# A change to a kernel

A Trainium2 kernel in raw Bass for eight cores. Each change is traced through the code before it is run; then its result is given, and at the end why.

## The inputs

From the reference program:

~~~python
kernel_name = 'mk_decoder_postln_d2_seqx_r8_7922b2'
~~~

The reference program's inputs, by name, type and shape, before any split over the cores:

~~~text
x: float32 [4, 256, 256]
itok_BxS_13_99985: int32 [4, 256]
ctx_2048: float32 [4, 256, 256]
pos_BxS2: int32 [4, 256]
itok_BxS_4096_4607: int32 [4, 256]
L0_attn_W_in: float32 [256, 1024]
L0_attn_conv_w: float32 [512, 1, 3]
L0_attn_conv_b: float32 [512]
L0_attn_W_x: float32 [512, 160]
L0_attn_W_dt: float32 [128, 512]
L0_attn_b_dt: float32 [512]
L0_attn_A_log: float32 [512, 16]
L0_attn_D: float32 [512]
L0_attn_W_out: float32 [512, 256]
L0_ffn_in_gamma: float32 [256]
L0_ffn_in_beta: float32 [256]
L0_ffn_agg_w: float32 [256, 256]
L0_ffn_agg_b: float32 [256]
L0_ffn_pn_gamma: float32 [256]
L0_ffn_pn_beta: float32 [256]
L0_ffn_d1_w: float32 [256, 1024]
L0_ffn_d1_b: float32 [1024]
L0_ffn_d2_w: float32 [1024, 256]
L0_ffn_d2_b: float32 [256]
L0_ffn_bc_w: float32 [256, 256]
L0_ffn_bc_b: float32 [256]
L0_ffn_gate_w: float32 [256, 256]
L0_ffn_gate_b: float32 [256]
L0_ffn_out_gamma: float32 [256]
L0_ffn_out_beta: float32 [256]
L1_attn_in_proj_w: float32 [10304, 256]
L1_attn_conv_w: float32 [6144, 1, 4]
L1_attn_conv_b: float32 [6144]
L1_attn_dt_bias: float32 [64]
L1_attn_A_log: float32 [64]
L1_attn_D: float32 [64]
L1_attn_norm_w: float32 [4096]
L1_attn_out_proj_w: float32 [256, 4096]
L1_xattn_Wq: float32 [2048, 256]
L1_xattn_Wk: float32 [512, 256]
L1_xattn_Wv: float32 [512, 256]
L1_xattn_Wo: float32 [256, 2048]
L1_xattn_q_norm_w: float32 [128]
L1_xattn_k_norm_w: float32 [128]
L1_ffn_router_weight: float32 [8, 256]
L1_ffn_gate_up_proj: float32 [8, 352, 256]
L1_ffn_down_proj: float32 [8, 256, 176]
L1_ffn_sh_gate_w: float32 [704, 256]
L1_ffn_sh_up_w: float32 [704, 256]
L1_ffn_sh_down_w: float32 [256, 704]
L1_ffn_shared_gate_w: float32 [1, 256]
~~~

## The kernel

This version passes the check below. Parts that the changes do not touch are left out, as marked.

~~~python
from contextlib import ExitStack
import numpy as np
import concourse.bass as bass
from concourse import mybir
F32 = mybir.dt.float32
F32R = mybir.dt.float32r
BF16 = mybir.dt.bfloat16
I32 = mybir.dt.int32
U32 = mybir.dt.uint32
ALU = mybir.AluOpType
ACT = mybir.ActivationFunctionType
AX = mybir.AxisListType
P = 128
CORES = 8
BATCH, SEQ, DM = 4, 256, 256
PAIR = CORES // BATCH
TOK = SEQ
# ... lines 18 to 23 stand in the diff
SI = SH * SP
QH, KVH, HD = 16, 4, 128
REP = QH // KVH
NE, IM, ISH = 8, 176, 704
FH = 1024
K_STEPS = 4
# ... lines 30 to 46 left out
class Link:
    def __init__(self, eng, sem):
        self.eng, self.sem, self.n = eng, sem, 0
    def mark(self, ins):
        self.n = self.n + 1
        return ins.then_inc(self.sem, 1)
    def wait(self, but=0):
        self.eng.wait_ge(self.sem, self.n - but)
    def __call__(self, ins):
        self.mark(ins)
        self.wait()
# ... lines 58 to 61 left out
def rsqrt_seed(v, link, out, half, sign=1):
    magic = 0x5F3759DF - (1 << 22) - (1 << 31 if sign < 0 else 0)
    link(v.tensor_scalar(out.bitcast(I32), half.bitcast(I32), -0.5, float(magic), ALU.mult, ALU.add))
def half_of(v, half, var, eps, scale=1.0):
    return v.tensor_scalar(half, var, 0.5 * scale, 0.5 * eps, ALU.mult, ALU.add)
def rsqrt_on_vector(v, link, out, var, tmp, eps, scale=1.0):
# ... lines 68 to 73 stand in the diff
    rsqrt_seed(v, link, out, half, sign=-1)
    for _ in range(NEWTON):
        for c in each:
            link.wait(but=n - 1)
            link.mark(v.scalar_tensor_tensor(out=part[:, c], in0=out[:, c], scalar=half[:, c], in1=out[:, c], op0=ALU.mult, op1=ALU.mult))
        for c in each:
            link.wait(but=n - 1)
            link.mark(v.scalar_tensor_tensor(out=out[:, c], in0=part[:, c], scalar=1.5, in1=out[:, c], op0=ALU.subtract, op1=ALU.mult))
    link.wait()
def rsqrt_wide(v, link, out, half, tmp):
    part, _ = tmp
# ... lines 85 to 87 left out
        link(v.scalar_tensor_tensor(out=part, in0=part, scalar=-1.0, in1=half, op0=ALU.mult, op1=ALU.mult))
        link(v.scalar_tensor_tensor(out=out, in0=part, scalar=1.5, in1=out, op0=ALU.add, op1=ALU.mult))
def rsqrt_through_psum(v, link, out, half, part):
    rsqrt_seed(v, link, out, half)
    for _ in range(NEWTON):
        link(v.scalar_tensor_tensor(out=part, in0=half, scalar=-1.0, in1=out, op0=ALU.mult, op1=ALU.mult))
        link(v.tensor_tensor(part, part, out, ALU.mult))
        link(v.scalar_tensor_tensor(out=out, in0=part, scalar=1.5, in1=out, op0=ALU.add, op1=ALU.mult))
# ... lines 96 to 107 left out
class Shared:
    def __init__(self, nc, ctx, out):
        sb = lambda name, shape, dt=F32: ctx.enter_context(nc.sbuf_tensor(name, shape, dt))
        self.nc, self.ctx, self.out = nc, ctx, out
        self.stored = self.sem("stored")
        self.all = Tokens(sb, "x", NT, parts=True)
        self.own = Tokens(sb, "own", 1, parts=False)
        self.ahead_loaded = {stage: self.sem(f"ahead_{stage}") for stage in Ahead.STAGES}
        self.half = sb("half", [P, PAIR])
# ... lines 117 to 125 left out
        self.half_ident_made = self.sem("half_ident_made")
        self.stats = sb("stats", [P, NT, 6])
# ... lines 128 to 134 stand in the diff
    def bring_in(self, act, function):
        act.activation(self.looked_at[:, self.looks:self.looks + 1], self.ones[:, 0:1], function)
        self.looks = self.looks + 1
# ... lines 138 to 140 left out
    def tmp(self, n, parts=P):
        return [self.rs_tmp[0:parts, k, 0:n] for k in range(2)]
class PostNorm:
    def __init__(self, sh, tag, x, banks, order=(0, 1)):
        self.sh, self.x, self.banks, self.order = sh, x, banks, order[0:x.n]
# ... lines 146 to 151 stand in the diff
    def add_up(self, v, link, t):
        tok, sh = self.x.tok, self.sh
# ... lines 154 to 160 stand in the diff
    def split(self, v):
        for t in range(self.x.n):
            part = (slice(None), slice(None), slice(t * P, (t + 1) * P))
# ... lines 164 to 167 left out
    def vector(self, v, add=None, one_by_one=False):
        sh, tok, n = self.sh, self.x.tok, self.x.n
        link = Link(v, self.link)
        if one_by_one:
            for t in self.order:
                self.add_up(v, link, t)
        else:
            for t in range(n):
                v.wait_ge(self.y_ready, t + 1)
                link.mark(add(t) if add else v.tensor_tensor(tok[:, t, :], tok[:, t, :], sh.psum[:, self.banks[t], 0:DM], ALU.add))
            for t in range(n):
# ... lines 179 to 188 stand in the diff
        pe.wait_ge(self.y_ready, self.x.n)
        self.sh.keep_clock(pe, spare, busy[0])
# ... lines 191 to 193 left out
    def turn(self, pe, t):
        pe.wait_ge(self.normed, self.order.index(t) + 1)
# ... lines 196 to 199 left out
    def wait_feat(self, eng):
        eng.wait_ge(self.x_feat_ready, self.x.n)
# ... lines 202 to 207 stand in the diff
        act.wait_ge(self.turned, self.order.index(t) + 1)
        act.activation(self.x.feat[:, :, t * P:(t + 1) * P],
                       self.sh.psum[:, self.banks[t], 0:DM].rearrange("p (c n) -> p c n", c=KC),
                       ACT.Copy).then_inc(self.x_feat_ready, 1)
# ... lines 212 to 223 left out
def stage_mamba(nc, sh, io):
    with ExitStack() as ctx:
        def sb(name, shape, dt=F32):
            return ctx.enter_context(nc.sbuf_tensor(name, shape, dt))
# ... lines 228 to 243 left out
        s = sh.sem
# ... lines 245 to 253 left out
            "dt_mm", "dt_positive", "abs_made", "log_done", "dt_ready", "dtu_ready"))
        b_loaded = [s(f"m_b_loaded{i}") for i in range(MS // PIECE)]
# ... lines 256 to 261 stand in the diff
        first_made, rest_made, second_made, third_made = (s("m_" + n) for n in (
            "first_made", "rest_made", "second_made", "third_made"))
        sh.kv_hi_made, ctx_hi_made, ctx_lo_made = (s("m_" + n) for n in ("kv_hi_made", "ctx_hi_made", "ctx_lo_made"))
# ... lines 265 to 267 left out
        norm = PostNorm(sh, "m", sh.all, banks=(0, 1))
        psum = sh.psum
# ... lines 270 to 323 left out
            sh.thought.load(sp, io)
        @block.gpsimd
# ... lines 326 to 331 stand in the diff
            def take_first(q):
                w, piece = piece_at(q)
# ... lines 334 to 337 left out
            def read_far_out(n):
# ... lines 339 to 342 left out
                else:
                    pool.wait_ge(summed, FAR[j - 1] + 1)
# ... lines 345 to 360 left out
        def split_late(pool):
            hi, lo = sh.attention.ctx_parts
            sh.experts.wait(pool)
# ... lines 364 to 370 left out
        sh.split_late = split_late
        @block.tensor
        def _(pe):
# ... lines 374 to 412 left out
            for n in range(MS):
# ... lines 414 to 416 left out
                for h, part in enumerate(HALVES):
# ... lines 418 to 426 left out
                    elif h == 1:
                        mm.then_inc(summed, 1)
# ... lines 429 to 438 left out
            for t in range(NT):
                for k in range(MC // 2, MC):
                    mm = output(k, t)
                mm.then_inc(norm.y_ready, 1)
# ... lines 443 to 448 left out
        def _(act):
# ... lines 450 to 452 left out
            def step(m, exists):
                if exists(0):
                    act.wait_ge(proj_done, m + 1)
                    act.activation(acc[:, m, :], psum[:, m, 0:TOK], ACT.Identity, bias=small[:, col["conv_b"]][:, m:m + 1],
                                   scale=small[:, col["conv_w"]][:, 3 * m + 1:3 * m + 2]).then_inc(acc_made, 1)
# ... lines 458 to 462 left out
            act.activation(flat_a, small[:, col["a_log"]], ACT.Exp).then_inc(a_ready, 1)
# ... lines 464 to 467 left out
            for h, part in enumerate(HALVES):
                for m in range(part.start, part.stop):
                    act.wait_ge(dt_mm, m + 1)
                    act.activation(soft[:, m, :], psum[:, m, 0:TOK], ACT.Abs,
                                   bias=small[:, col["b_dt"]][:, m:m + 1]).then_inc(abs_made, 1)
                act.wait_ge(abs_made, part.stop)
                act.activation(soft[:, part, :], soft[:, part, :], ACT.Exp, scale=-1.0).then_inc(ln_ready, 1)
            for h, part in enumerate(HALVES):
                act.wait_ge(ln_ready, h + 1)
                act.activation(soft[:, part, :], soft[:, part, :], ACT.Ln, bias=1.0).then_inc(log_done, 1)
# ... lines 478 to 485 left out
            for n in range(MS):
# ... lines 487 to 495 left out
                if n == 0:
                    sh.thought_up.wait(act)
                if n == SUMS_FROM:
                    sh.thought_down.wait(act)
# ... lines 500 to 509 left out
                act.activation(gate[:, part, :], gate[:, part, :], ACT.Silu).then_inc(gate_done, 1)
            for q in range(PARTED, 2 * PARTED):
# ... lines 512 to 517 stand in the diff
            link = Link(v, v_link)
            w = small[:, col["conv_w"]]
            v.wait_ge(small_loaded, 16)
# ... lines 521 to 527 left out
            sh.thought_small.wait(v)
# ... lines 529 to 551 left out
            flat = lambda tile, slot: tile[:, slot, :, :].rearrange("p m n -> p (m n)")
# ... lines 553 to 563 left out
            def read_out(n):
# ... lines 565 to 567 left out
                if k >= 2:
                    v.wait_ge(summed, near[k - 2] + 1)
                for tiles in [slice(0, MC)] if n < MS - 1 else HALVES:
                    shape = [P, tiles.stop - tiles.start, TOK]
                    v.tensor_tensor(read[:, k % 2, tiles, :], state[:, n % SLOTS, tiles, :],
                                    psum[:, C + k % 2, 0:TOK].unsqueeze(1).broadcast_to(shape), ALU.mult).then_inc(read_ready, 1)
# ... lines 574 to 586 left out
            v.tensor_scalar(th.d2_mean[:, :], th.d2_mean[:, :], 1.0 / DM, None, ALU.mult).then_inc(means_made, 1)
# ... lines 588 to 590 left out
        sh.came = norm
        return block
ROPE = HD // 2
KT = 2 * SEQ // P
NS = KT + REP
NTAB = KT + 1
# ... lines 597 to 602 left out
class Rope:
# ... lines 604 to 607 left out
    def scratch(self, sh, sb):
# ... lines 609 to 614 left out
        self.reduced, self.looked_up, self.minus_made, self.made, self.quarter_made, self.folded = (sh.sem("r_" + n) for n in (
            "reduced", "looked_up", "minus_made", "made", "quarter_made", "folded"))
    def angles(self, v, link):
        arg, pos_f = self.arg, self.pos_f
        shape = [P, NTAB, ROPE]
        self.group.wait(v)
# ... lines 621 to 632 left out
        link(v.scalar_tensor_tensor(out=rem[:, :, :], in0=self.cyc[:, :, :], scalar=-(PI_1, PI_2, PI_3)[part],
                                    in1=(rem if part else self.arg)[:, :, :], op0=ALU.mult, op1=ALU.add))
# ... lines 635 to 660 left out
class Ahead:
    STAGES = ("positions", "ids", "thought_small", "thought_up", "thought_down", "experts", "thought", "attention_split", "ssd_d", "ssd", "attention", "moe")
    def __init__(self, sh, stage, ctx, side=None):
        self.nc, self.ctx, self.side, self.loaded, self.loads = sh.nc, ctx, side, sh.ahead_loaded[stage], []
    def plain(self, name, shape, dt=F32):
        return self.ctx.enter_context(self.nc.sbuf_tensor(name, shape, dt, side=self.side))
    def tile(self, source, shape, spread=False, dt=F32):
# ... lines 668 to 675 left out
    def wait(self, eng):
        eng.wait_ge(self.loaded, 16 * len(self.loads))
# ... lines 678 to 707 left out
    sh.thought_small = Ahead(sh, "thought_small", ctx, side="right")
# ... lines 709 to 713 left out
    sh.ctx_feat, sh.ctx_own = w.tile("ctx_feat", [P, KC, BATCH, SEQ]), w.tile("ctx_own", [P, KC, SEQ])
# ... lines 715 to 724 left out
    late.ctx_val, late.ms = late.plain("a_ctx_val", [P, KVH, NT, HD]), late.plain("a_ms", [P, KVH, NS])
# ... lines 726 to 739 left out
    w.agg_w, w.bc_w, w.gate_w = (w.tile("f_" + n, [P, KC, DM]) for n in ("agg_w", "bc_w", "gate_w"))
# ... lines 741 to 749 left out
class Triple:
    def __init__(self, group, name, raw, k, n):
        self.n = k * n
        flat = lambda t: t[:, :, :].rearrange("p k n -> p (k n)")
        tiles = [group.plain(f"{name}_part{i}", [P, k, n], BF16) for i in range(3)]
        self.rest = flat(raw)
        self.tiles, self.parts = tiles, [flat(t) for t in tiles]
# ... lines 757 to 779 left out
def stage_token_experts(nc, sh, io):
    FC = SEQ // P
    sh.attention_late = ahead_attention(sh, sh.ctx)
    sh.half_ident = sh.ctx.enter_context(nc.sbuf_tensor("half_ident", [P, PAIR, P], F32))
    sh.ssd_ctx = ExitStack()
    sh.ssd = ahead_ssd(sh, sh.ssd_ctx)
    with ExitStack() as ctx:
        def sb(name, shape, dt=F32):
            return ctx.enter_context(nc.sbuf_tensor(name, shape, dt))
# ... lines 789 to 792 left out
        s = sh.sem
        own_ready, v_link = s("e_own_ready"), s("e_v_link")
        came = sh.came
# ... lines 796 to 798 left out
        norm = PostNorm(sh, "e", sh.all, banks=(6, 7), order=(1, 0))
        psum, ctxw = sh.psum, sh.ctx_feat
        steps = [(e, f) for e in range(NEX) for f in range(FC)]
        BANKS, BIAS = 5, th.BIAS
        block = Programs()
        @block.sync
        def _(sp):
            came.wait_feat(sp)
# ... lines 807 to 809 left out
        def _(pool):
            came.wait_feat(pool)
            sh.rope.quarter_turn(pool)
            ssd_constants(pool, sh.ssd, tri, const)
            shape = [P, PAIR, P]
            pool.tensor_tensor(sh.half_ident[:, :, :], sh.ident[:, :].unsqueeze(1).broadcast_to(shape),
                               sh.half[:, :].unsqueeze(2).broadcast_to(shape), ALU.mult).then_inc(sh.half_ident_made, 1)
# ... lines 817 to 819 left out
        def _(pe):
            sh.experts.wait(pe)
# ... lines 822 to 829 left out
            for t in norm.order:
                for j in range(NEX * FC):
                    if t == norm.order[0]:
                        pe.wait_ge(hid_done, j + 1)
                    mm = pe.matmul(psum[:, 6 + t, 0:DM], hid[:, j, t * P:(t + 1) * P], ctxw[:, j % FC, j // FC, :],
                                   start=j == 0, stop=j == NEX * FC - 1)
                mm.then_inc(norm.y_ready, 1)
            norm.turn(pe, norm.order[0])
        @block.scalar
        def _(act):
            for j in range(len(steps)):
# ... lines 841 to 847 stand in the diff
            rope = sh.rope
            wide = lambda e: mask[:, e, :].unsqueeze(1).broadcast_to([P, KC, TOK])
            came.wait_feat(v)
# ... lines 851 to 863 left out
            total = psum[:, BIAS, 3 * FH // P:3 * FH // P + 1]
            link.mark(v.scalar_tensor_tensor(out=th.d2_bias[:, :], in0=total.broadcast_to([P, KC]), scalar=-1.0 / DM,
                                             in1=th.small[:, th.col["d2_b"]], op0=ALU.mult, op1=ALU.add))
            link.mark(v.tensor_scalar(th.d2_bias_mean[:, :], total, 1.0 / DM, None, ALU.mult))
            link(v.tensor_reduce(th.d1_bias[:, :], triples(psum, BIAS, FH // P), AX.X, ALU.add))
# ... lines 869 to 875 stand in the diff
        return block
def stage_thought(nc, sh, io):
    HC = FH // P
    with sh.thought_ctx as ctx:
        def sb(name, shape, dt=F32):
            return ctx.enter_context(nc.sbuf_tensor(name, shape, dt))
        a, x, came = sh.thought, sh.all, sh.came
# ... lines 883 to 885 left out
        cen, sq, u, biased = (sb("f_" + n, [P, KC]) for n in ("cen", "sq", "u", "biased"))
        last_and_beta = sb("f_last_and_beta", [P, KC, 2])
        u_rest, u_parts = sb("f_u_rest", [P, KC]), sb("f_u_parts", [P, KC, 3], BF16)
        sq_sum, thought_sum, mean, dot = (sb("f_" + n, [P, 1]) for n in ("sq_sum", "thought_sum", "mean", "dot"))
        two_rs = sb("f_rs", [P, 2])
        rs, other_rs = two_rs[:, 0:1], two_rs[:, 1:2]
        agg_bias, down = sb("f_agg_bias", [P, KC]), sb("f_down", [P, KC])
        pre, hid, hid_rest, dots = (sb("f_" + n, [P, HC]) for n in ("pre", "hid", "hid_rest", "dots"))
        hid_parts = sb("f_hid_parts", [P, HC, 3], BF16)
        s = sh.sem
        v_link = s("f_v_link")
        u_ready, sq_ready, thought_summed, pre_ready, hid_ready, dot_ready, thought_ready = (s("f_" + n) for n in (
# ... lines 898 to 903 stand in the diff
        norm = PostNorm(sh, "f", x, banks=(0, 1))
        psum = sh.psum
        last = x.feat[:, :, SEQ - 1]
        SUM, UP, DOWN, MEAN, GATE, BC, X_BETA = 0, 1, 2, 3, 4, 5, 7
        total, step_mean = psum[:, SUM, 0:1], psum[:, MEAN, 0:1]
# ... lines 909 to 911 left out
        def _(pe):
# ... lines 913 to 928 left out
            a.wait(pe)
            pe.wait_ge(came.x_feat_ready, 1)
            sums(total, last).then_inc(summed, 1)
            pe.wait_ge(sq_ready, 1)
            sums(total, sq_sum[:, :]).then_inc(summed, 1)
# ... lines 934 to 940 left out
            sums(total, thought_sum[:, :]).then_inc(summed, 1)
            came.turn(pe, came.order[1])
            for i in range(K_STEPS):
                pe.wait_ge(sq_ready, i + 2)
                sums(total, sq_sum[:, :]).then_inc(summed, 1)
                pe.wait_ge(u_ready, i + 2)
                column_product(pe, triples(psum, UP, HC), a.d1, u_parts, HC, KC).then_inc(up_mm, 1)
                if i == 0:
                    came.wait_feat(pe)
# ... lines 950 to 957 left out
            for k in range(KC):
                mm = pe.matmul(psum[:, BC, 0:DM], thought[:, k:k + 1].broadcast_to([P, P]), a.bc_w[:, k, :],
                               start=False, stop=k == KC - 1, skip_group_check=True)
            mm.then_inc(bc_mm, 1)
            for part in range(2 * NT):
                add_beta(part)
# ... lines 964 to 977 stand in the diff
            link = Link(v, v_link)
            vec = lambda name: small[:, col[name]]
            minus_mean = lambda out, src: v.scalar_tensor_tensor(out=out, in0=total.broadcast_to([P, KC]), scalar=-1.0 / DM,
                                                                 in1=src, op0=ALU.mult, op1=ALU.add)
            def squares():
# ... lines 983 to 990 stand in the diff
            link(minus_mean(cen[:, :], last))
            squares()
            v.tensor_tensor(last_and_beta[:, :, 0], cen[:, :], vec("in_g"), ALU.mult)
# ... lines 994 to 1003 stand in the diff
                                   op0=ALU.mult, op1=ALU.add, accum_out=thought_sum[:, :]).then_inc(thought_summed, 1)
            came.normalise(v, other, other_rs)
            v.wait_ge(summed, 3)
            link.mark(v.tensor_scalar(mean[:, :], total, 1.0 / DM, None, ALU.mult))
            link(minus_mean(cen[:, :], thought[:, :]))
            for i in range(K_STEPS):
# ... lines 1010 to 1035 left out
            for t in range(NT):
                link.mark(v.tensor_tensor(mixed[:, t, :], gate[:, t, :], psum[:, BC, 0:DM], ALU.mult))
            for t in range(NT):
                link.wait(but=1)
                link.mark(v.tensor_tensor(mixed[:, t, :], mixed[:, t, :], x.tok[:, t, :], ALU.add))
            for t in range(NT):
# ... lines 1042 to 1054 stand in the diff
            norm.vector(v, add=lambda t: v.scalar_tensor_tensor(out=x.tok[:, t, :], in0=mixed[:, t, :], scalar=sh.rstd[:, t:t + 1],
                                                                in1=psum[:, X_BETA, t * DM:(t + 1) * DM], op0=ALU.mult, op1=ALU.add))
        sh.came = norm
# ... lines 1058 to 1066 left out
def read_kv(act, sh, bank, sq, first, g, val, done):
# ... lines 1068 to 1070 left out
    act.activation(val[:, g, :, :], kv_tiles(sh, bank)[:, :, HD:2 * HD], ACT.Copy).then_inc(done, 1)
class ContextKV:
    BANK = 0
    def __init__(self, sh, scratch):
        self.sh, self.sq = sh, scratch.rearrange("p (g t n) -> p g t n", g=KVH, t=NT)
        self.mm, self.read = sh.sem("a_ctx_mm"), sh.sem("a_ctx_read")
# ... lines 1077 to 1084 left out
QUAD = P // CS
# ... lines 1086 to 1097 left out
RING_IN, RING_OUT = 2, 3
# ... lines 1099 to 1120 left out
def stage_ssd(nc, sh, io):
    with sh.ssd_ctx as ctx:
        def sb(name, shape, dt=F32):
            return ctx.enter_context(nc.sbuf_tensor(name, shape, dt))
# ... lines 1125 to 1140 left out
        rs = sb("s_rs", [P, NT])
        cum_eye = sb("s_cum_eye", [P, BATCH_ROUNDS, NT, HR, CS])
        cum_dram = nc.dram_tensor("s_cum_dram", [NBATCH, NT, QUAD, CS * HB], F32, kind="Internal").ap()
        s = sh.sem
# ... lines 1145 to 1161 left out
        norm = PostNorm(sh, "h", x, banks=(4, 5))
        context = sh.context = ContextKV(sh, cum_rows[:, 0].rearrange("p t n h -> p (t n h)"))
        psum = sh.psum
        X0, Z, HT, Y0, OUT, BC = 0, 2, 3, 4, 6, 7
        bank = lambda b: psum[:, b, :].rearrange("p (a n) -> p a n", a=2)
        flat = lambda ap: ap.rearrange("p a n -> p (a n)")
# ... lines 1168 to 1189 left out
        def _(sp):
            def load_in(i, which):
                if i >= NPAIR:
                    return
                q, last = i % RING_IN, i - RING_IN
# ... lines 1195 to 1239 left out
        def _(pe):
# ... lines 1241 to 1335 left out
            def step(i, exists):
# ... lines 1337 to 1362 left out
            k.wait(pe)
# ... lines 1364 to 1372 left out
        def _(act):
            link = Link(act, a_link)
            def last_tap(dst, b, rows, done):
                for f, row in enumerate(rows):
                    w = k.conv[:, row, :]
                    act.activation(dst[:, f, :], bank(b)[:, f, :], ACT.Identity, bias=w[:, SK:SK + 1],
                                   scale=w[:, SK - 1:SK]).then_inc(done, 1)
# ... lines 1380 to 1389 left out
            def bc_silu(r):
                act.wait_ge(bc_conv, r + 1)
                act.activation(flat(bc[:, r % 2]), flat(bc[:, r % 2]), ACT.Silu).then_inc(bc_done, 1)
            def exponentials(first, count):
                act.wait_ge(seg_done, first + count)
                slots = seg[:, first % BATCH_ROUNDS:first % BATCH_ROUNDS + count].rearrange("p r a t h n -> p (r a t h n)")
                act.activation(slots, slots, ACT.Exp).then_inc(exp_done, count)
# ... lines 1397 to 1403 left out
            def step(i, exists):
# ... lines 1405 to 1408 left out
                if exists(1):
# ... lines 1410 to 1412 left out
                    act.activation(flat(hid[:, (i - 1) % 2]), psum[:, HT, :], ACT.Copy).then_inc(hid_done, 1)
# ... lines 1414 to 1417 left out
                    for f in range(2):
                        act.activation(w_out[:, q, f, :], w_out[:, q, f, :], ACT.Copy,
                                       scale=k.norm_w[:, 2 * (i - 1) + f:2 * (i - 1) + f + 1]).then_inc(w_scaled, 1)
                if exists(2):
                    act.wait_ge(yg_done, i - 1)
                    if i >= 4:
# ... lines 1424 to 1430 stand in the diff
                            exponentials(r, 1)
                    act.wait_ge(conv, i + 1)
                    act.activation(flat(acc[:, i % 2]), flat(acc[:, i % 2]), ACT.Silu).then_inc(u_done, 1)
# ... lines 1434 to 1436 left out
                    act.activation(flat(gate[:, i % 2]), psum[:, Z, :], ACT.Silu).then_inc(gate_done, 1)
# ... lines 1438 to 1445 left out
            k.wait(act)
# ... lines 1447 to 1449 left out
            act.activation(dt_f[:, :], psum[0:SH, BC, 0:TOK], ACT.Identity, bias=k.head[:, 0:1]).then_inc(dt_biased, 1)
# ... lines 1451 to 1453 left out
            act.activation(a_f[:, :], a_f[:, :], ACT.Ln, bias=1.0).then_inc(log_done, 1)
# ... lines 1455 to 1467 left out
        def _(pool):
            link = Link(pool, p_link)
            def spread_d(c):
                part = slice(c * SH // QUAD, (c + 1) * SH // QUAD)
                shape = [P, SH // QUAD, CS]
                pool.tensor_tensor(k.d_eye[:, part, :], k.d[:, part].unsqueeze(2).broadcast_to(shape),
                                   k.eye_c[:, :].unsqueeze(1).broadcast_to(shape), ALU.mult).then_inc(d_spread, 1)
# ... lines 1475 to 1500 left out
            def step(i, exists):
# ... lines 1502 to 1517 left out
            k.first.wait(pool)
# ... lines 1519 to 1534 left out
        def _(v):
            link = Link(v, v_link)
            def convolve(dst, b, rows, done):
                for back in range(1, SK):
                    for f, row in enumerate(rows):
                        if back > 1:
                            link.wait(but=1)
                        ins = v.scalar_tensor_tensor(out=dst[:, f, back:SEQ], in0=bank(b)[:, f, 0:SEQ - back],
# ... lines 1543 to 1581 left out
            def step(i, exists):
                b, q = divmod(i, SB)
                if exists(2):
# ... lines 1585 to 1589 left out
                    v.tensor_tensor(flat(yg[:, i % 2]), psum[:, Y0 + i % 2, :], flat(gate[:, i % 2]), ALU.mult).then_inc(yg_done, 1)
# ... lines 1591 to 1606 left out
            k.wait(v)
# ... lines 1608 to 1626 left out
            v.sem_inc(norm.y_ready, NT)
            norm.vector(v, add=lambda t: v.scalar_tensor_tensor(
                out=x.tok[:, t, :], in0=bank(OUT)[:, t, :], scalar=rs[:, t:t + 1], in1=x.tok[:, t, :], op0=ALU.mult, op1=ALU.add))
        sh.came = norm
        return block
def stage_attention(nc, sh, io):
    sh.moe = ahead_moe(sh, sh.ctx)
    with ExitStack() as ctx:
        def sb(name, shape, dt=F32):
            return ctx.enter_context(nc.sbuf_tensor(name, shape, dt))
# ... lines 1637 to 1639 left out
        NORMS = (0, 1), (1, 2), (2, KVH)
# ... lines 1641 to 1643 left out
        ms, rs = sh.attention_late.ms, sb("a_rs", [P, KVH, NS])
# ... lines 1645 to 1648 left out
        neg_max, bias, total, inv = (sb("a_" + n, [P, 2]) for n in ("neg_max", "bias", "total", "inv"))
# ... lines 1650 to 1652 left out
        s = sh.sem
        (own_mm, own_ready, x_mm, q_mm, kt_mm, qt_mm, s_mm, p_mm, pv_mm, wo_mm) = (s("a_" + n) for n in (
            "own_mm", "own_ready", "x_mm", "q_mm", "kt_mm", "qt_mm", "s_mm", "p_mm", "pv_mm", "wo_mm"))
        (x_read, q_read, k_hi, q_hi, exp_done, p_turned, attn_read) = (s("a_" + n) for n in (
# ... lines 1657 to 1663 stand in the diff
        norm, came = PostNorm(sh, "a", own, banks=(OUT,)), sh.came
        q_bank = lambda g: psum[:, Q + g % 2, :]
        values_of = lambda g, t: sh.attention_late.ctx_val[:, g, t, :] if t < NT else val[:, g, t - NT, :]
        FIRST, LAST = -2, QH + 2
# ... lines 1668 to 1672 left out
        def _(sp):
            came.wait_feat(sp)
            sh.moe.load(sp, io)
        @block.gpsimd
        def _(pool):
            def add_keys(g):
                pool.wait_ge(ctx_parts_done, g + 1)
                pool.wait_ge(k_parts, g + 1)
                pool.tensor_tensor(k_rot[:, g], k_rot[:, g], k_t2[:, g], ALU.add).then_inc(k_sum, 1)
            def add_queries(g):
                pool.wait_ge(q_parts, g + 1)
                pool.tensor_tensor(q_rot[:, g], q_rot[:, g], q_t2[:, g % 2], ALU.add).then_inc(q_rot_done, 1)
            def norm_keys(g, b):
                pool.wait_ge(k_sum, g + 1)
                pool.wait_ge(factors_done, b + 1)
                flat = k_rot[:, g].rearrange("p t a n -> p t (a n)")
                pool.tensor_tensor(flat, flat, rs[:, g, 0:KT].unsqueeze(2).broadcast_to([P, KT, HD]), ALU.mult).then_inc(k_rot_done, 1)
# ... lines 1690 to 1700 left out
        def _(pe):
# ... lines 1702 to 1711 left out
            def turn_queries(g):
                pe.wait_ge(q_rot_done, g + 1)
# ... lines 1714 to 1720 left out
            def turn_keys(g):
                pe.wait_ge(k_rot_done, g + 1)
# ... lines 1723 to 1753 left out
            def output(n):
# ... lines 1755 to 1758 left out
                mm.then_inc(wo_mm if n < QH - 1 else norm.y_ready, 1)
            def turn_own():
                pe.wait_ge(came.normed, NT)
# ... lines 1762 to 1769 left out
            sh.attention_late.wait(pe)
            came.wait_feat(pe)
            came.wait_parts(pe)
# ... lines 1773 to 1794 left out
        def _(act):
            def read_x(g):
                act.wait_ge(x_mm, g + 1)
                if g >= 1:
                    act.wait_ge(x_read, g)
                read_kv(act, sh, X + g % 2, sq, NT, g, val, x_read)
            def read_q(g):
                act.wait_ge(q_mm, g + 1)
                if g >= 1:
                    act.wait_ge(q_read, g)
                for h in range(REP):
# ... lines 1806 to 1811 stand in the diff
            def first_part_q(g):
                act.wait_ge(qt_mm, g + 1)
                act.activation(q_f[0][:, g, :, :].rearrange("p h n -> p (h n)"), psum[:, Q_TURN, :], ACT.Copy).then_inc(q_hi, 1)
            def exps(n, g, h):
# ... lines 1816 to 1818 left out
                act.activation(prob[:, n % 2, :], psum[:, SCORE + n % 2, :], ACT.Exp, bias=bias[:, n % 2:n % 2 + 1],
                               scale=q_scale[:, g, h:h + 1], accum_out=total[:, n % 2:n % 2 + 1]).then_inc(exp_done, 1)
# ... lines 1821 to 1825 left out
            def scale_probs(n):
                act.wait_ge(inv_done, n + 1)
                act.activation(prob[:, n % 2, :], prob[:, n % 2, :], ACT.Copy, scale=inv[:, n % 2:n % 2 + 1]).then_inc(scaled, 1)
# ... lines 1829 to 1836 left out
            for g in range(KVH):
                if g == KVH - 1:
                    first_part_q(0)
# ... lines 1840 to 1845 stand in the diff
                if 0 <= n - 1 < QH:
                    attended(n - 1)
                if 0 <= n < QH:
                    probs_turned(n)
                if 0 <= n + 1 < QH:
                    scale_probs(n + 1)
# ... lines 1852 to 1858 stand in the diff
            def take_own():
                link(v.tensor_scalar(own.tok[:, 0, :], x.tok[:, 0, :], sh.half[:, 0:1], None, ALU.mult))
                link(v.scalar_tensor_tensor(out=own.tok[:, 0, :], in0=x.tok[:, 1, :], scalar=sh.half[:, 1:2],
                                            in1=own.tok[:, 0, :], op0=ALU.mult, op1=ALU.add))
            def rotate(rot, t2, src, cos, sin, done):
                src = src.rearrange("p t (a n) -> p t a n", a=2)
                link.mark(v.tensor_tensor(rot, src, cos, ALU.mult))
# ... lines 1866 to 1872 left out
            def rotate_x(g):
                v.wait_ge(x_read, g + 1)
                rotate_keys(g, X + g % 2, slice(NT, KT), k_parts)
            def rotate_q(g):
                v.wait_ge(q_read, g + 1)
                if g >= 2:
                    v.wait_ge(q_rot_done, g - 1)
# ... lines 1880 to 1882 left out
            def factors(b):
                first, end = NORMS[b]
# ... lines 1885 to 1895 stand in the diff
                rsqrt_wide(v, link, flat(rs), flat(ms), sh.tmp((end - first) * NS))
                v.tensor_scalar(q_scale[:, g, :], rs[:, g, KT:NS], HD ** -0.5, None, ALU.mult).then_inc(factors_done, 1)
# ... lines 1898 to 1904 left out
            def maxima(n, g, h):
# ... lines 1906 to 1912 left out
                v.tensor_tensor(bias[:, p], neg_max[:, p], q_scale[:, g, h:h + 1], ALU.mult).then_inc(bias_done, 1)
            def invert_total(n):
# ... lines 1915 to 1918 left out
                v.reciprocal(inv[:, p], total[:, p]).then_inc(inv_done, 1)
# ... lines 1920 to 1945 left out
        sh.came = norm
        return block
NSH = ISH // IM
NV = NE + NSH
IC = 2
IP = IM // IC
def stage_moe(nc, sh, io):
    with ExitStack() as ctx:
        def sb(name, shape, dt=F32):
            return ctx.enter_context(nc.sbuf_tensor(name, shape, dt))
# ... lines 1956 to 1958 left out
        neg_max, total = sb("x_neg_max", [P, 1]), sb("x_total", [P, 1])
# ... lines 1960 to 1965 left out
        s = sh.sem
# ... lines 1967 to 1973 left out
        GU, TURN, OUT, ROUTE = 0, RING, RING + 2, RING + 3
        norm, came = PostNorm(sh, "x", x, banks=(OUT,)), sh.came
        psum = sh.psum
        block = Programs()
        @block.sync
        def _(sp):
            sp.wait_ge(norm.normed, 1)
# ... lines 1981 to 1983 left out
        def _(pool):
            came.wait_feat(pool)
# ... lines 1986 to 1989 left out
        def _(pe):
            sh.moe.wait(pe)
            came.wait_feat(pe)
# ... lines 1993 to 1995 left out
            def step(e, exists):
# ... lines 1997 to 2021 left out
        def _(act):
            act.wait_ge(shifted_done, 1)
            act.activation(shifted[:, :], shifted[:, :], ACT.Exp).then_inc(r_act, 1)
            act.wait_ge(turned_over, 1)
            act.activation(share[:, NE:NV], minus_gate[:, 0:1].broadcast_to([P, NSH]), ACT.Exp).then_inc(r_act, 1)
            sh.bring_in(act, ACT.Silu)
            def step(e, exists):
# ... lines 2029 to 2033 left out
                if exists(1):
                    act.wait_ge(ht_mm, e)
                    if exists(3):
# ... lines 2037 to 2043 stand in the diff
            v.wait_ge(r_mm, 1)
            v.tensor_copy(logit[:, :], psum[:, ROUTE, 0:NE + 1]).then_inc(logit_ready, 1)
# ... lines 2046 to 2065 left out
            v.reciprocal(share[:, NE:NV], share[:, NE:NV]).then_inc(shared_done, 1)
# ... lines 2067 to 2074 left out
            v.wait_ge(dn_mm, NV)
            v.sem_inc(norm.y_ready, 1)
# ... lines 2077 to 2080 left out
    before = nc.snapshot_sems()
    sh.came = None
# ... lines 2083 to 2108 left out
        sh = Shared(nc, ctx, out)
# ... lines 2110 to 2113 left out
def lay_out(i):
# ... lines 2115 to 2133 left out
    tiles = lambda a, n: a.T.reshape(KC, P, -1, n).transpose(2, 1, 0, 3)
# ... lines 2135 to 2158 left out
def lay_out_core(i, core):
    b, half = divmod(core, PAIR)
# ... lines 2161 to 2182 left out
~~~

## The check

Each version is built for the chip and then run in the instruction-level simulator with its race detector on. The run must end, and the outputs must be finite and agree with the reference within bounds. A version can fail by a data race, a semaphore race, a deadlock, NaN or inf, wrong values, a read of memory that it has not written, or a refusal by the build. The simulator fills memory that was never written with NaN and refuses most reads of bytes that still belong to an earlier tile.

## Change 1, to the kernel above

~~~diff
--- before.py
+++ after.py
@@ -18,6 +18,7 @@
 NT = TOK // P
 KC = DM // P
 LN_EPS = 1e-5
+FF_EPS = 1e-6
 MI, MS, MR = 512, 16, 128
 MC = MI // P
 SH, SP, SG, SK, CS = 64, 64, 8, 4, 32
@@ -68,6 +69,19 @@
     half, part = tmp
     link(half_of(v, half, var, eps, scale))
     rsqrt_of_half(v, link, out, half, part)
+ROOT = ACT.Abs_reciprocal_sqrt
+def minus_half_of(v, out, var, eps, scale=1.0):
+    return v.tensor_scalar(out, var, -0.5 * scale, -0.5 * eps, ALU.mult, ALU.add)
+def refine(v, link, root, minus_half, part):
+    n = root.shape[-1]
+    each = [slice(j, j + 1) for j in range(n)]
+    link.wait()
+    for c in each:
+        link.mark(v.scalar_tensor_tensor(out=part[:, c], in0=root[:, c], scalar=minus_half[:, c], in1=root[:, c], op0=ALU.mult, op1=ALU.mult))
+    for c in each:
+        link.wait(but=n - 1)
+        link.mark(v.scalar_tensor_tensor(out=root[:, c], in0=part[:, c], scalar=1.5, in1=root[:, c], op0=ALU.add, op1=ALU.mult))
+    link.wait()
 def rsqrt_of_half(v, link, out, half, part):
     n = out.shape[-1]
     each = [slice(j, j + 1) for j in range(n)]
@@ -128,7 +142,8 @@
         self.mean_var = sb("mean_var", [P, NT, 2])
         self.rstd = sb("rstd", [P, NT])
         self.rs_tmp = sb("rs_tmp", [P, 2, 16])
-        self.looked_at, self.looks = sb("looked_at", [P, 16]), 0
+        self.looked_at, self.looks = sb("looked_at", [P, 48]), 0
+        self.eps = sb("eps", [P, 2])
         self.psum = ctx.enter_context(nc.psum_tensor("psum", [P, 8, 512], F32))
     def sem(self, name):
         return self.nc.alloc_semaphore(name=name)
@@ -146,6 +161,7 @@
         self.y_ready = sh.sem(f"{tag}_y_ready")
         self.link = sh.sem(f"{tag}_norm_link")
         self.normed = sh.sem(f"{tag}_normed")
+        self.var_ready, self.rooted = sh.sem(f"{tag}_var_ready"), sh.sem(f"{tag}_rooted")
         self.turned = sh.sem(f"{tag}_turned")
         self.x_feat_ready = sh.sem(f"{tag}_x_feat")
         self.hi_ready, self.lo_ready = sh.sem(f"{tag}_x_hi"), sh.sem(f"{tag}_x_lo")
@@ -154,7 +170,12 @@
         v.wait_ge(self.y_ready, self.order.index(t) + 1)
         link(v.tensor_tensor(tok[:, t, :], tok[:, t, :], sh.psum[:, self.banks[t], 0:DM], ALU.add))
         link(v.bn_stats(sh.stats[:, t, :], tok[:, t, :]))
-        link(v.bn_aggr(sh.mean_var[:, t, :], sh.stats[:, t, :]))
+        v.bn_aggr(sh.mean_var[:, t, :], sh.stats[:, t, :]).then_inc(self.var_ready, 1)
+    def prepare(self, act):
+        self.sh.bring_in(act, ROOT)
+    def root(self, act, tiles, ready):
+        act.wait_ge(self.var_ready, ready)
+        act.activation(self.sh.rstd[:, tiles], self.sh.mean_var[:, tiles, 1], ROOT, bias=self.sh.eps[:, 0:1]).then_inc(self.rooted, 1)
     def normalise(self, v, t, rstd):
         tok = self.x.tok
         v.tensor_scalar(tok[:, t, :], tok[:, t, :], self.sh.mean_var[:, t, 0:1], rstd, ALU.subtract, ALU.mult).then_inc(self.normed, 1)
@@ -179,10 +200,13 @@
                 link.wait(but=n - 1)
                 link.mark(v.bn_stats(sh.stats[:, t, :], tok[:, t, :]))
             for t in range(n):
-                link.wait(but=n - 1)
-                link.mark(v.bn_aggr(sh.mean_var[:, t, :], sh.stats[:, t, :]))
-            link.wait()
-        rsqrt_on_vector(v, link, sh.rstd[:, 0:n], sh.mean_var[:, 0:n, 1], sh.tmp(n), LN_EPS)
+                link.wait(but=n - 1 - t)
+                v.bn_aggr(sh.mean_var[:, t, :], sh.stats[:, t, :]).then_inc(self.var_ready, 1)
+        v.wait_ge(self.var_ready, n)
+        minus_half, part = sh.tmp(n)
+        link.mark(minus_half_of(v, minus_half, sh.mean_var[:, 0:n, 1], LN_EPS))
+        v.wait_ge(self.rooted, 1)
+        refine(v, link, sh.rstd[:, 0:n], minus_half, part)
         for t in range(n):
             self.normalise(v, t, sh.rstd[:, t:t + 1])
     def tensor(self, pe, busy=(0, 0), spare=None):
@@ -202,6 +226,7 @@
     def wait_parts(self, eng):
         eng.wait_ge(self.lo_ready, self.x.n)
     def scalar(self, act):
+        self.root(act, slice(0, self.x.n), self.x.n)
         for t in range(self.x.n):
             self.take(act, t)
     def take(self, act, t):
@@ -256,6 +281,7 @@
         decay_ready, drive_ready, scan_done, read_ready, summed = (s("m_" + n) for n in (
             "decay_ready", "drive_ready", "scan_done", "read_ready", "summed"))
         y_gated, v_link = s("m_y_gated"), s("m_v_link")
+        eps_made = s("m_eps_made")
         resets_made, z_kept, c_mm = s("m_resets_made"), s("m_z_kept"), s("m_c_mm")
         c_far_loaded, far_ready = s("m_c_far_loaded"), s("m_far_ready")
         near = [n for n in range(MS) if n not in FAR]
@@ -326,6 +352,8 @@
         def _(pool):
             pool.memset(sh.ones[:, :], 1.0).then_inc(const_made, 1)
             pool.memset(sh.ident[:, :], 0.0).then_inc(const_made, 1)
+            pool.memset(sh.eps[:, 0:1], LN_EPS).then_inc(eps_made, 1)
+            pool.memset(sh.eps[:, 1:2], FF_EPS).then_inc(eps_made, 1)
             pool.wait_ge(const_made, 2)
             pool.affine_select(out=sh.ident[:, :], in_=sh.ident[:, :], compare_op=ALU.not_equal, fill=1.0,
                                base=0, pattern=[[-1, P]], channel_multiplier=1).then_inc(const_made, 1)
@@ -512,6 +540,8 @@
                 make_second(q)
             sh.attention.wait(act)
             act.activation(kv_hi, w_kv, ACT.Copy).then_inc(sh.kv_hi_made, 1)
+            norm.prepare(act)
+            act.wait_ge(eps_made, 2)
             norm.scalar(act)
         @block.vector
         def _(v):
@@ -841,7 +871,10 @@
                 act.wait_ge(pre_done, j + 1)
                 act.activation(hid[:, j, :], psum[:, j % BANKS, 0:TOK], ACT.Silu).then_inc(silu_done, 1)
             sh.rope.look_up(act)
-            norm.take(act, norm.order[0])
+            norm.prepare(act)
+            last = norm.order[0]
+            norm.root(act, slice(last, last + 1), 1)
+            norm.take(act, last)
         @block.vector
         def _(v):
             link, n_link = Link(v, v_link), Link(v, norm.link)
@@ -869,7 +902,11 @@
             link(v.tensor_tensor(th.d1_bias[:, :], th.d1_bias[:, :], th.small[:, th.col["d1_b"]], ALU.add))
             last = norm.order[0]
             norm.add_up(v, n_link, last)
-            rsqrt_on_vector(v, n_link, sh.rstd[:, last:last + 1], sh.mean_var[:, last, 1:2], sh.tmp(1), LN_EPS)
+            v.wait_ge(norm.var_ready, 1)
+            minus_half, part = sh.tmp(1)
+            n_link.mark(minus_half_of(v, minus_half, sh.mean_var[:, last, 1:2], LN_EPS))
+            v.wait_ge(norm.rooted, 1)
+            refine(v, n_link, sh.rstd[:, last:last + 1], minus_half, part)
             norm.normalise(v, last, sh.rstd[:, last:last + 1])
             norm.add_up(v, n_link, norm.order[1])
         sh.came = norm
@@ -898,6 +935,7 @@
             "u_ready", "sq_ready", "thought_summed", "pre_ready", "hid_ready", "dot_ready", "thought_ready"))
         summed, means_mm, up_mm, down_mm, gate_mm, bc_mm = (s("f_" + n) for n in (
             "summed", "means_mm", "up_mm", "down_mm", "gate_mm", "bc_mm"))
+        rooted, out_var, out_rooted = (s("f_" + n) for n in ("rooted", "out_var", "out_rooted"))
         gelu_done, gate_ready, beta_added, kv_lo_made = (s("f_" + n) for n in ("gelu_done", "gate_ready", "beta_added", "kv_lo_made"))
         w_kv, kv_hi, kv_lo = (w[:, :, :, :].rearrange("p c g n -> p (c g n)") for w in [sh.attention.kv] + sh.attention.kv_parts)
         cut = KC * KVH * 2 * HD // K_STEPS
@@ -964,14 +1002,26 @@
             norm.tensor(pe)
         @block.scalar
         def _(act):
-            sh.bring_in(act, ACT.Gelu)
-            came.take(act, came.order[1])
+            other = came.order[1]
+            act.wait_ge(came.var_ready, 2)
+            act.activation(other_rs, sh.mean_var[:, other, 1:2], ROOT, bias=sh.eps[:, 0:1]).then_inc(rooted, 1)
+            act.wait_ge(summed, 2)
+            act.activation(rs, total, ROOT, bias=sh.eps[:, 1:2], scale=1.0 / DM).then_inc(rooted, 1)
+            came.take(act, other)
             for i in range(K_STEPS):
+                act.wait_ge(summed, i + 4)
+                act.activation(rs, total, ROOT, bias=sh.eps[:, 1:2], scale=1.0 / DM).then_inc(rooted, 1)
+                sh.bring_in(act, ACT.Gelu)
                 act.wait_ge(pre_ready, i + 1)
                 act.activation(hid[:, :], pre[:, :], ACT.Gelu).then_inc(gelu_done, 1)
                 act.activation(hid_parts[:, :, 0], pre[:, :], ACT.Gelu).then_inc(gelu_done, 1)
+                if i < K_STEPS - 1:
+                    sh.bring_in(act, ROOT)
             act.wait_ge(gate_mm, NT)
             act.activation(gate[:, :, :].rearrange("p t n -> p (t n)"), psum[:, GATE, :], ACT.Sigmoid).then_inc(gate_ready, 1)
+            norm.prepare(act)
+            act.wait_ge(out_var, NT)
+            act.activation(sh.rstd[:, :], sh.mean_var[:, :, 1], ROOT, bias=sh.eps[:, 1:2]).then_inc(out_rooted, 1)
             norm.scalar(act)
         @block.vector
         def _(v):
@@ -983,8 +1033,11 @@
                 v.scalar_tensor_tensor(out=sq[:, :], in0=cen[:, :], scalar=1.0, in1=cen[:, :], op0=ALU.mult, op1=ALU.mult,
                                        accum_out=sq_sum[:, :]).then_inc(sq_ready, 1)
             def norm_factor(n):
+                minus_half, part = sh.tmp(1)
                 v.wait_ge(summed, n)
-                rsqrt_on_vector(v, link, rs, total, sh.tmp(1), 1e-6, scale=1.0 / DM)
+                link.mark(minus_half_of(v, minus_half, total, FF_EPS, 1.0 / DM))
+                v.wait_ge(rooted, n - 1)
+                refine(v, link, rs, minus_half, part)
             v.wait_ge(sh.rope.made, 8)
             v.wait_ge(sh.kv_hi_made, 1)
             v.wait_ge(summed, 1)
@@ -994,10 +1047,12 @@
             v.tensor_copy(last_and_beta[:, :, 1], vec("in_b")).then_inc(u_ready, 1)
             half, part = sh.tmp(2)
             other = came.order[1]
-            link.mark(half_of(v, half[:, 1:2], sh.mean_var[:, other, 1:2], LN_EPS))
+            v.wait_ge(came.var_ready, 2)
+            link.mark(minus_half_of(v, half[:, 1:2], sh.mean_var[:, other, 1:2], LN_EPS))
             v.wait_ge(summed, 2)
-            link(half_of(v, half[:, 0:1], total, 1e-6, 1.0 / DM))
-            rsqrt_of_half(v, link, two_rs[:, :], half, part)
+            link.mark(minus_half_of(v, half[:, 0:1], total, FF_EPS, 1.0 / DM))
+            v.wait_ge(rooted, 2)
+            refine(v, link, two_rs[:, :], half, part)
             v.wait_ge(up_mm, 1)
             link(v.tensor_tensor(agg_bias[:, :], agg[:, :, 1], vec("agg_b"), ALU.add))
             v.scalar_tensor_tensor(out=thought[:, :], in0=agg[:, :, 0], scalar=rs, in1=agg_bias[:, :],
@@ -1042,13 +1097,16 @@
                 link.wait(but=1)
                 link.mark(v.bn_stats(sh.stats[:, t, :], mixed[:, t, :]))
             for t in range(NT):
-                link.wait(but=1)
-                link.mark(v.bn_aggr(sh.mean_var[:, t, :], sh.stats[:, t, :]))
+                link.wait(but=NT - 1 - t)
+                v.bn_aggr(sh.mean_var[:, t, :], sh.stats[:, t, :]).then_inc(out_var, 1)
             for t in range(NT):
-                link.wait(but=1)
+                v.wait_ge(out_var, t + 1)
                 link.mark(v.scalar_tensor_tensor(out=mixed[:, t, :], in0=mixed[:, t, :], scalar=sh.mean_var[:, t, 0:1],
                                                  in1=a.out_g[:, :], op0=ALU.subtract, op1=ALU.mult))
-            rsqrt_on_vector(v, link, sh.rstd[:, :], sh.mean_var[:, :, 1], sh.tmp(NT), 1e-6)
+            minus_half, part = sh.tmp(NT)
+            link.mark(minus_half_of(v, minus_half, sh.mean_var[:, :, 1], FF_EPS))
+            v.wait_ge(out_rooted, 1)
+            refine(v, link, sh.rstd[:, :], minus_half, part)
             v.wait_ge(beta_added, NT)
             v.wait_ge(kv_lo_made, K_STEPS)
             v.sem_inc(norm.y_ready, NT)
@@ -1424,7 +1482,7 @@
                         act.wait_ge(sq_added, i - 2)
                     act.activation(flat(sq[:, i % 2]), flat(yg[:, i % 2]), ACT.Square).then_inc(sq_done, 1)
                 if i == NPAIR:
-                    sh.bring_in(act, ACT.Exp)
+                    norm.prepare(act)
                 if exists(0):
                     if i == 0:
                         for r in range(BATCH_ROUNDS):
@@ -1657,7 +1715,7 @@
             "x_read", "q_read", "k_hi", "q_hi", "exp_done", "p_turned", "attn_read"))
         (ctx_parts_done, k_parts, q_parts, factors_done, k_split, q_split, bias_done, scaled, v_link) = (s("a_" + n) for n in (
             "ctx_parts_done", "k_parts", "q_parts", "factors_done", "k_split", "q_split", "bias_done", "scaled", "v_link"))
-        k_sum, k_rot_done, q_rot_done, inv_done = (s("a_" + n) for n in ("k_sum", "k_rot_done", "q_rot_done", "inv_done"))
+        k_sum, k_rot_done, q_rot_done, inv_done, rooted = (s("a_" + n) for n in ("k_sum", "k_rot_done", "q_rot_done", "inv_done", "rooted"))
         psum = sh.psum
         CTX, X, Q, OWN = ContextKV.BANK, 4, 6, 7
         SCORE, K_TURN, Q_TURN, TURN, OUT, PV = 0, 2, 3, 4, 5, 6
@@ -1806,6 +1864,10 @@
                     ins = act.activation(sq[:, NT + h, :], q_bank(g)[:, h * P:(h + 1) * P], ACT.Square,
                                          accum_out=ms[:, g, KT + h:KT + h + 1])
                 ins.then_inc(q_read, 1)
+            def root(g):
+                act.wait_ge(x_read, g + 1)
+                act.wait_ge(q_read, g + 1)
+                act.activation(rs[:, g, :], ms[:, g, :], ROOT, bias=sh.eps[:, 1:2], scale=1.0 / HD).then_inc(rooted, 1)
             def first_part_k(g):
                 act.wait_ge(kt_mm, g + 1)
                 act.activation(k_f[0][:, g, :], psum[:, K_TURN, :], ACT.Copy).then_inc(k_hi, 1)
@@ -1840,6 +1902,11 @@
                     first_part_k(0)
                 read_x(g)
                 read_q(g)
+                if g < 2:
+                    root(g)
+                if g == 1:
+                    sh.bring_in(act, ACT.Exp)
+            norm_prepared = LAST - 3
             for n in range(FIRST, LAST):
                 if 0 <= n + 1 < QH:
                     exps(n + 1, (n + 1) // REP, (n + 1) % REP)
@@ -1852,7 +1919,10 @@
                 for g in later(n, 4):
                     first_part_k(g)
                     first_part_q(g)
+                if n == norm_prepared:
+                    norm.prepare(act)
             norm.scalar(act)
+            sh.bring_in(act, ACT.Exp)
         @block.vector
         def _(v):
             link = Link(v, v_link)
@@ -1885,11 +1955,13 @@
                 g = slice(first, end)
                 flat = lambda t: t[:, g, :].rearrange("p g n -> p (g n)")
                 if end <= 2:
-                    half, part = (psum[:, SCORE + 1, k * NS:(k + 1) * NS] for k in range(2))
-                    link.wait()
+                    minus_half, part = (psum[:, SCORE + 1, k * NS:(k + 1) * NS] for k in range(2))
                     v.wait_ge(ctx_parts_done, KVH)
-                    link(v.tensor_scalar(half, flat(ms), 0.5 / HD, 0.5e-6, ALU.mult, ALU.add))
-                    rsqrt_through_psum(v, link, flat(rs), half, part)
+                    link(minus_half_of(v, minus_half, flat(ms), FF_EPS, 1.0 / HD))
+                    v.wait_ge(rooted, end)
+                    link(v.tensor_tensor(part, minus_half, flat(rs), ALU.mult))
+                    link(v.tensor_tensor(part, part, flat(rs), ALU.mult))
+                    link(v.scalar_tensor_tensor(out=flat(rs), in0=part, scalar=1.5, in1=flat(rs), op0=ALU.add, op1=ALU.mult))
                     v.tensor_scalar(q_scale[:, first, :], rs[:, first, KT:NS], HD ** -0.5, None, ALU.mult).then_inc(factors_done, 1)
                     return
                 link(v.tensor_scalar(flat(ms), flat(ms), 0.5 / HD, 0.5e-6, ALU.mult, ALU.add))
@@ -2037,7 +2109,10 @@
                         act.wait_ge(dn_mm, e - 2)
                     act.activation(hid_f[:, (e - 1) % 2, :, :].rearrange("p c n -> p (c n)"), psum[0:IP, TURN + (e - 1) % 2, 0:IC * P],
                                    ACT.Copy).then_inc(ht_read, 1)
+                if e == NV - 1:
+                    norm.prepare(act)
             pipeline(NV, step, 1)
+            norm.root(act, slice(0, 1), 1)
         @block.vector
         def _(v):
             link = Link(v, v_link)
~~~

### Trace

1. The diff, hunk by hunk.
 - `FF_EPS`, `ROOT`, `minus_half_of` and `refine` are added: a ScalarE root followed by one Newton step on VectorE.
 - `looked_at` grows from 16 to 48 columns and `eps` [P, 2] is new, 136 bytes per partition in all.
 - `PostNorm` gains `var_ready`, `rooted`, `prepare` and `root`. `add_up`, `vector` and `scalar` change; buffers are `mean_var`, `rstd` and `rs_tmp`.
 - Mamba: two pool memsets into `eps`, with `eps_made`.
 - Token experts: a root for tile 1 only.
 - Thought: `rooted`, `out_var`, `out_rooted`. ScalarE reads `total` (bank SUM = 0) and writes `rs` and `other_rs`.
 - SSD: `prepare` replaces the Exp look.
 - Attention: `root(g)` for g < 2, with `rs`, `ms`, PSUM bank 1 and its own `rooted`.
 - MoE: `prepare` and one `root`.

2. Arithmetic. With h = -0.5·(scale·var + eps), `refine` forms part = (root·h)·root, then (part + 1.5)·root. This is the Newton step for an inverse root. For n = 2 the first pass makes two marks. The second pass waits on one of them, marks a third, and waits on two. Each part is complete before its use, and the last `link.wait()` covers both columns.

3. Does dropping the link on `bn_aggr` break its input order? In `vector`, n = 2, the last two marks are the `bn_stats`. `link.wait(but=n - 1 - t)` leaves one open for t = 0 and none for t = 1, so the right statistic is complete. `v.wait_ge(self.var_ready, n)` then orders `mean_var` before `minus_half_of`. ScalarE waits on the same count in `root`. With n = 1 the slice is [P, 1] and the count is 1. Closed.

4. `eps` and the looks. Pool writes both `eps` columns; ScalarE executes `act.wait_ge(eps_made, 2)` before the first root, and all later roots follow on that engine. Every look writes its own column. Printed looks: mamba one, experts one, thought four Gelu plus three ROOT plus one, SSD one, attention two Exp plus one, MoE two. That is 17, and the unprinted ones would have to exceed 31 to overrun 48. The ordering of `ones` before mamba's `prepare` depends on omitted lines.

5. Token experts. `order=(1, 0)`; the first `add_up` makes `var_ready` 1. ScalarE roots column 1 at that count, `rooted` becomes 1, and VectorE refines and normalises. The second `add_up` makes `var_ready` 2, which the thought stage awaits. The waits are monotone with a single producer each, so no semaphore race shows.

6. Thought, counts. PE makes `summed` 1 (last), 2 (squares), 3 (thought), then i + 4. ScalarE makes `rooted` 1 from `other_rs`, 2 from `rs`, then i + 3 in each trip. `norm_factor(n)` waits for `rooted` n - 1: summed 4 pairs with rooted 3, and summed 7 with rooted 6. The call lines are omitted, but the arithmetic fits n = i + 4. ScalarE's `came.take` needs `came.turn`, which PE runs after summed 3. That needs only `rooted` 2, already issued. No cycle.

7. Can PE overwrite `total` under ScalarE's read? The third sum waits on `thought_sum`, produced after VectorE passed `v.wait_ge(rooted, 2)`. Completion of ScalarE's read is therefore included. The loop has the same chain through `rooted` and `sq_ready`. Closed.

8. Can ScalarE and VectorE be in bank 0 at once? ScalarE: `act.wait_ge(summed, 2)` then `act.activation(rs, total, ROOT, ...)`. VectorE: `v.wait_ge(summed, 2)` then `minus_half_of(v, half[:, 0:1], total, ...)`. Both read `psum[:, 0, 0:1]` on all 128 partitions, and both are released by the same PE increment. The only later edge, `rooted` 2, comes after VectorE's read has been issued, so it does not separate them. The loop repeats this: `act.wait_ge(summed, i + 4)` against `v.wait_ge(summed, n)`, at 4, 5, 6 and 7.

9. Is a pair of reads harmless? The Trainium skill's PSUM page says two engines on the same bank and quadrant at once raise a collision, ScalarE read with VectorE read included, and that such reads can return wrong data. The bytes are not in dispute, but the bank is. Before the change only VectorE read `total`. Elsewhere the kernel keeps such readers apart: `rotate_x` waits on `x_read` and `rotate_q` on `q_read`, ScalarE's completions, although rotation needs only PE's result. The suspicion does not close: it is an unordered bank access.

10. The early write of `f_rs`. VectorE opens the stage with `v.wait_ge(sh.rope.made, 8)` before its first write to stage tiles. ScalarE now writes `other_rs` after only `came.var_ready` 2, with no wait on `rope.made`. If rope scratch lies under `f_rs` and Pool is still in it, this is a second race. The allocation of that scratch is omitted, so this remains possible only.

11. Thought, the output norm. `out_var` counts to 2, ScalarE writes `rstd`, and `out_rooted` 1 releases `refine`. `norm.vector` reads that `rstd` in its add, and its later `bn_aggr` raises `norm.var_ready` to 2 before ScalarE overwrites `rstd`. Closed.

12. Attention. `root(g)` waits `x_read` and `q_read` at g + 1, both on ScalarE's in-order queue after the squares. `factors(0)` waits `rooted` 1 and `factors(1)` waits 2, matching `end`. Each VectorE step has at most one PSUM tensor input. Removing the opening `link.wait()` leaves `ctx_parts_done` guarding bank 1. `norm_prepared` is 15, inside range(-2, 18). The tail group g = 2, 3 keeps `rsqrt_wide`.

13. SSD's ScalarE tail is omitted, so whether it calls `norm.scalar` cannot be read. MoE's root waits for `var_ready` 1 and VectorE waits for `rooted` 1; this closes.

14. Weighing. The counts, the arithmetic and the buffer lifetimes that are printed hold up. The fault met first is bank 0 in the thought stage, where ScalarE and VectorE start from the same `summed` value with no edge between their reads. The forecast is a PSUM bank conflict, reported as a race. The doubt is whether the detector counts a pair of reads.

Verdict before the run: it fails with a data race (chance of passing: 39 in 100).

### Result

The version was refused by the build.

~~~text
AssertionError: semaphore name "f_rooted" already allocated
  line 2158, in run_group: programs = [stage(nc, sh, io) for stage in group]
  line 942, in stage_thought: norm = PostNorm(sh, "f", x, banks=(0, 1))
  line 164, in __init__: self.var_ready, self.rooted = sh.sem(f"{tag}_var_ready"), sh.sem(f"{tag}_rooted")
  line 149, in sem: return self.nc.alloc_semaphore(name=name)
~~~

## Trying a fix

The message says that the semaphore name "f_rooted" is already allocated when `PostNorm.__init__` asks for it. In `stage_thought`, the added line `rooted, out_var, out_rooted = (s("f_" + n) ...)` takes "f_rooted" first. Then `PostNorm(sh, "f", x, banks=(0, 1))` builds `f"{tag}_rooted"` with tag "f", which is the same string. Both lines come from the change. Attention repeats the slip: its added `rooted` takes "a_rooted", and `PostNorm(sh, "a", own, banks=(OUT,))` asks for that name afterwards. The stages need both semaphores, since they count different roots, so a repair has to supply distinct names. Renaming in `PostNorm`, after the pattern of `f"{tag}_norm_link"`, mends both stages with one line and also keeps `var_ready` clear of stage names.

~~~diff
--- before.py
+++ after.py
@@ -162,5 +162,5 @@
         self.link = sh.sem(f"{tag}_norm_link")
         self.normed = sh.sem(f"{tag}_normed")
-        self.var_ready, self.rooted = sh.sem(f"{tag}_var_ready"), sh.sem(f"{tag}_rooted")
+        self.var_ready, self.rooted = sh.sem(f"{tag}_norm_var_ready"), sh.sem(f"{tag}_norm_rooted")
         self.turned = sh.sem(f"{tag}_turned")
         self.x_feat_ready = sh.sem(f"{tag}_x_feat")
~~~

The stage semaphores keep "f_rooted" and "a_rooted", while the norms ask for names with "_norm_" in them, and no printed name matches those. Waits and counts are unchanged. The check may now expose what the refusal hid: ScalarE and VectorE reading `total` in bank 0 together, the write of `f_rs` before `rope.made` is known to be 8, or too many semaphores. The printed counts otherwise agree, so passing is somewhat more likely than not. Chance of passing: 62 in 100.

The patched version failed with a data race.

~~~text
PsumBankConflict: PSUM bank conflict (core 0): Activation READ(psum) and the earlier DVE READ(psum) both use PSUM bank 0, partitions 0-31, and nothing orders them: the earlier instruction is DVE instruction #121 and engine Activation is only synchronized with DVE instructions through #117. Two engines may not access one 2048-byte PSUM bank within the same 32-partition quadrant at the same time, reads included and whether or not their bytes overlap (here partitions 0-127 on DVE and 0-127 on Activation): the bank is one single-ported RAM per partition and the hardware does not arbitrate. On trn2 the NEFF runs to completion and NRT reports TRAINIUM_NC_ERROR_TYPE_PSUM_COLLISION (NRT_EXEC_COMPLETED_WITH_ERR, code 1004), a colliding read can return corrupted data and a colliding Activation or DVE write is mostly dropped; measured for every pairing of a PE write, an Activation read or write and a DVE read or write in one block, clean across quadrants and across banks. Order the two with a semaphore wait, or put them on different banks. (neuron-cc's scheduler fences such pairs, in a pass con
~~~

### A second try, on top of the first

The name clash is gone, and a bank conflict that it hid now shows; the message is cut. It fits step 8. In `stage_thought`, ScalarE waits for `summed` 2 and reads `total` in bank 0. `summed` 2 follows `sq_ready` 1, so ScalarE is synchronized with VectorE only through `squares()`. Four VectorE instructions follow: `last_and_beta` multiply and copy, then `minus_half_of` on `mean_var` and on `total`. With `squares()` as #117, the last is #121. The change set it off by giving ScalarE a read of `total` beside VectorE's. A repair can order the two reads. The awaited `rooted` already marks the end of ScalarE's read, so moving that wait up suffices, without a new semaphore. `norm_factor` has the same slip and the same cure.

~~~diff
--- before.py
+++ after.py
@@ -1036,6 +1036,6 @@
                 minus_half, part = sh.tmp(1)
                 v.wait_ge(summed, n)
+                v.wait_ge(rooted, n - 1)
                 link.mark(minus_half_of(v, minus_half, total, FF_EPS, 1.0 / DM))
-                v.wait_ge(rooted, n - 1)
                 refine(v, link, rs, minus_half, part)
             v.wait_ge(sh.rope.made, 8)
@@ -1051,6 +1051,6 @@
             link.mark(minus_half_of(v, half[:, 1:2], sh.mean_var[:, other, 1:2], LN_EPS))
             v.wait_ge(summed, 2)
+            v.wait_ge(rooted, 2)
             link.mark(minus_half_of(v, half[:, 0:1], total, FF_EPS, 1.0 / DM))
-            v.wait_ge(rooted, 2)
             refine(v, link, two_rs[:, :], half, part)
             v.wait_ge(up_mm, 1)
~~~

VectorE now reads `total` only after ScalarE's root of it is complete, and ScalarE's next read follows a later `sq_ready` and `summed`, after VectorE's read. ScalarE's roots up to each awaited count need nothing from VectorE beyond the moved wait, so no cycle arises, and no count changes. The run had already passed the first write into `f_rs`. Later stages, attention above all, have not been reached and could hide another fault. Chance of passing: 77 in 100.

The patched version passed the check.

The run confirms both cures: no name clash is left, and `total` is read by ScalarE and VectorE in turn; the patched version was not run on a chip. The rename gives each semaphore its own name, the two moved waits are needed order, and every root is kept. What goes is the overlap of VectorE's `minus_half_of` on `total` with ScalarE's root. The attention half of the rename and the wait in `norm_factor` were not tested alone. The calls of `norm_factor` stand in left-out lines, so that its `rooted` count n - 1 marks ScalarE's read of the same `total` rests on n being i + 4, as step 6 inferred.

## Why change 1 failed

One name belongs to one semaphore, a rule that the message of `alloc_semaphore` states. Before the change `PostNorm` asked for no name ending in "_rooted", so no stage list could meet it.

The second fault falls under the rule of the Trainium skill's PSUM page: two engines must be kept apart by bank and quadrant, reads included. Before the change VectorE alone read `total`, so there was no ScalarE read of it to order.

The trace in hindsight. No step visited the names. Step 1 listed `var_ready` and `rooted` for `PostNorm` and `rooted` again for the thought stage and attention, and step 6 counted each Python variable as its own semaphore; the strings were never expanded. Step 12 passed over the second clash. Step 4 also added wrongly: the looks it lists come to 16, not 17, so the unprinted ones would have to exceed 32 to overrun 48; no fault turns on this.

The verdict named a data race, but the build refused the version first. Steps 8 and 9 were borne out once the names differed, and step 14's doubt is answered: the detector counts a pair of reads. Step 10's suspicion brought no report: the patched version passed with ScalarE's early write of `f_rs` still in it and no wait on `rope.made` before it.

To carry over. When a change adds a semaphore whose name is built from a class's tag, expand the string for every instance and compare it with each name that the stages build from the same prefix, before tracing any counts. A refusal by the build leaves every race that the trace found still to be answered.
